# A change to a kernel

A Trainium2 kernel in Tile for eight cores. Each change is traced through the code before it is run; then its result is given, and at the end why.

## The inputs

From the reference program:

~~~python
kernel_name = 'mk_adaln_d1_jaxref_r8_9bf67d'
~~~

The reference program's inputs, by name, type and shape, before any split over the cores:

~~~text
L0_attn_x: bfloat16 [4, 256, 256]
L0_attn_Wq: bfloat16 [256, 256]
L0_attn_bq: bfloat16 [256]
L0_attn_Wk: bfloat16 [256, 256]
L0_attn_bk: bfloat16 [256]
L0_attn_Wv: bfloat16 [256, 256]
L0_attn_bv: bfloat16 [256]
L0_attn_Wo: bfloat16 [256, 256]
L0_attn_bo: bfloat16 [256]
L0_ffn_gate_kernel: bfloat16 [256, 8]
L0_ffn_w0_kernel: bfloat16 [8, 256, 512]
L0_ffn_w1_kernel: bfloat16 [8, 256, 512]
L0_ffn_wo_kernel: bfloat16 [8, 512, 256]
L0_c: bfloat16 [4, 256]
L0_wmod: bfloat16 [256, 1536]
~~~

## The kernel

This version passes the check below.

~~~python
import concourse.bass as bass
from concourse import mybir
from concourse.libnrt import (
    PhysicalAddress,
    get_dma_mask_from_physical,
    logical_to_physical_core_id,
)
AF = mybir.ActivationFunctionType
ALU = mybir.AluOpType
AX = mybir.AxisListType
ET = mybir.EngineType
BF = mybir.dt.bfloat16
F32 = mybir.dt.float32
N_EXPERTS = 8
BANK = 2048
def input_shard_spec():
    batch = ("core_a", "core_b")
    return {"L0_attn_x": (batch, None, None), "L0_c": (batch, None)}
def kernel(tc, ins, outs):
    nc = tc.nc
    with (
        tc.sbuf_pool(name="sb", bufs=1) as sb,
        tc.psum_pool(name="ps", bufs=1) as ps,
        nc.allow_non_contiguous_dma(reason="bias and condition columns"),
        nc.allow_low_precision(reason="bf16 operands"),
    ):
        every = sb.tile([128, 8, 256], BF, name="every")
        with tc.manual_schedule(engines={ET.PE, ET.DVE, ET.Activation, ET.SP}):
            mine, spid = compute(tc, nc, sb, ps, ins, outs)
        gather(tc, nc, every, mine, spid, outs[0])
def gather(tc, nc, every, mine, spid, out):
    with tc.collective(replica_groups=[list(range(8))], shared_outs=[every[:]], sems=1) as cc:
        (recv,) = cc.sems
        for arm in tc.SwitchCoreId([ET.Pool], n=256):
            rank = arm.logical % 8
            me = int(arm) % 128
            core = lambda r: logical_to_physical_core_id(arm.logical - rank + r, arm.node_id_4, trn_type="TRN2")
            if rank == 0:
                cc.wait_entry_barrier(synchronizes=[])
                total = sum(bin(get_dma_mask_from_physical(core(r), me)).count("1") for r in range(1, 8))
                cc.wait_inc(recv, total, acquire=[every[:]])
            else:
                pa = PhysicalAddress.from_phys(core(0))
                cc.remote_dma(
                    every[:, rank, :], mine[:], remote_sem=recv, pid=pa.pnc, routing_id=pa.rid,
                    dma_engine_mask=get_dma_mask_from_physical(me, core(0)),
                )
    o_view = out.rearrange("b (h p) d -> p (b h) d", p=128)
    nc.scalar.dma_start(out=o_view[:, 0, :], in_=mine[:])
    nc.sync.dma_start(out=o_view[:, 1:8, :], in_=every[:, 1:8, :], cond=spid == 0)
def compute(tc, nc, sb, ps, ins, outs):
    pe, dve, act, pool = nc.tensor, nc.vector, nc.scalar, nc.gpsimd
    def bank(name, shape, b, dtype=F32):
        return ps.tile(shape, dtype, name=name, offset=b * BANK)
    def tile(name, shape, dtype=BF):
        return sb.tile(shape, dtype, name=name)
    x, c, wmod = ins["L0_attn_x"], ins["L0_c"], ins["L0_wmod"]
    x_sb = tile("x_sb", [128, 2, 256])
    nc.sync.dma_start(out=x_sb[:], in_=x[0].rearrange("(t p) d -> p t d", p=128))
    cT = tile("cT", [128, 2])
    act.dma_start(out=cT[:], in_=c[0].rearrange("(k p) -> p k", p=128))
    wm = tile("wm", [128, 2, 1536])
    wm_src = wmod.rearrange("(k p) n -> p k n", p=128)
    act.dma_start(out=wm[:, :, 0:512], in_=wm_src[:, :, 0:512])
    def load_w(name):
        t = tile("w" + name, [128, 2, 256])
        nc.sync.dma_start(out=t[:], in_=ins["L0_attn_W" + name].rearrange("(k p) n -> p k n", p=128))
        return t
    brow = tile("brow", [1, 3, 256])
    def load_b(i, name):
        nc.sync.dma_start(out=brow[:, i, :], in_=ins["L0_attn_b" + name][:].unsqueeze(0))
    wq = load_w("q")
    wk = load_w("k")
    load_b(0, "q")
    load_b(1, "k")
    wv = load_w("v")
    nc.sync.dma_start(out=wm[:, :, 512:1536], in_=wm_src[:, :, 512:1536])
    wo = load_w("o")
    load_b(2, "v")
    bo_bc = tile("bo_bc", [128, 256])
    nc.sync.dma_start(out=bo_bc[:], in_=ins["L0_attn_bo"][:].unsqueeze(0).broadcast_to([128, 256]))
    gate = tile("gate", [128, 2, 8])
    nc.sync.dma_start(out=gate[:], in_=ins["L0_ffn_gate_kernel"].rearrange("(k p) n -> p k n", p=128))
    spid = nc.sync.partition_id()
    x_own = tile("x_own", [128, 256])
    nc.sync.dma_start(out=x_own[:], in_=x[0, bass.ds((spid % 2) * 128, 128), :])
    w0s, w1s, wos = [], [], []
    for e in range(N_EXPERTS):
        for lst, n, k, m in ((w0s, "w0", 2, 512), (w1s, "w1", 2, 512), (wos, "wo", 4, 256)):
            t = tile(f"{n}_{e}", [128, k, m])
            nc.sync.dma_start(out=t[:], in_=ins[f"L0_ffn_{n}_kernel"][e].rearrange("(k p) n -> p k n", p=128))
            lst.append(t)
    warm = tile("warm", [128, 512])
    dve.memset(warm[:], 0.0)
    wq_pad = tile("wq_pad", [128, 2, 16, 32])
    wk_pad = tile("wk_pad", [128, 2, 16, 32])
    bpad = tile("bpad", [1, 2, 16, 32])
    mpad = tile("mpad", [128, 4, 2, 4, 32])
    v_sb = tile("v_sb", [128, 2, 16, 17])
    one = tile("one", [1, 1])
    dve.memset(one[:], 1.0)
    dve.memset(bpad[:], 0.0)
    dve.memset(bpad[:, 1, :, 16:17], 1.0)
    dve.memset(wq_pad[:], 0.0)
    dve.memset(wk_pad[:], 0.0)
    mhalf = tile("mhalf", [128, 1], F32)
    eps = tile("eps", [128, 1], F32)
    pool.memset(mhalf[:], -0.5)
    pool.memset(eps[:], 1e-5)
    ident = tile("ident", [128, 128])
    pool.memset(ident[:], 1.0)
    pool.affine_select(
        out=ident[:], in_=ident[:], compare_op=ALU.is_equal, fill=0.0, base=0,
        pattern=[[-1, 128]], channel_multiplier=1,
    )
    row0 = tile("row0", [128, 128])
    pool.memset(row0[:], 0.0)
    pool.memset(row0[0:1, :], 1.0)
    iota8 = tile("iota8", [128, 8], F32)
    for e in range(8):
        pool.memset(iota8[:, e : e + 1], float(e))
    pool.memset(mpad[:], 0.0)
    pool.memset(v_sb[:, :, :, 16:17], 1.0)
    def warm_up(b, n, cols=512):
        w_ps = bank("warm_ps", [128, 512], b)
        for _ in range(n):
            pe.matmul(w_ps[:, 0:cols], warm[:, 0:128], warm[:, 0:cols], start=True, stop=True)
    warm_up(7, 8)
    cth = tile("cth", [128, 2], F32)
    csg = tile("csg", [128, 2], F32)
    sc = tile("sc", [128, 2])
    act.activation(cth[:], cT[:], AF.Tanh, scale=0.5)
    st1 = tile("st1", [128, 2, 6], F32)
    mv1 = tile("mv1", [128, 2, 2], F32)
    ve1 = tile("ve1", [128, 2], F32)
    rs1 = tile("rs1", [128, 2], F32)
    for t in range(2):
        dve.bn_stats(st1[:, t, :], x_sb[:, t, :])
        dve.bn_aggr(mv1[:, t, :], st1[:, t, :])
        dve.tensor_scalar_add(ve1[:, t : t + 1], mv1[:, t, 1:2], 1e-5)
        pool.tensor_tensor(rs1[:, t : t + 1], ve1[:, t : t + 1], mhalf[:], op=ALU.pow)
        if t == 0:
            dve.tensor_scalar(csg[:], cth[:], 0.5, 0.5, op0=ALU.mult, op1=ALU.add)
            dve.tensor_mul(sc[:], csg[:], cT[:])
    modT_ps = bank("modT_ps", [128, 20], 0)
    def mod_cols(js):
        for j in js:
            for k in range(2):
                pe.matmul(modT_ps[:, j : j + 1], wm[:, k, j * 128 : j * 128 + 128], sc[:, k : k + 1], start=k == 0, stop=k == 1)
    mod_cols(range(4))
    modT = tile("modT", [128, 10], F32)
    xn = tile("xn", [128, 2, 256])
    for t in range(2):
        dve.tensor_scalar(xn[:, t, :], x_sb[:, t, :], mv1[:, t, 0:1], rs1[:, t : t + 1], op0=ALU.subtract, op1=ALU.mult)
    dve.tensor_copy(modT[:, 0:2], modT_ps[:, 0:2])
    dve.tensor_scalar_add(modT[:, 2:4], modT_ps[:, 2:4], 1.0)
    dve.tensor_copy(wq_pad[:, :, :, 0:16], wq[:].rearrange("p k (h j) -> p k h j", j=16))
    dve.tensor_copy(wk_pad[:, :, :, 0:16], wk[:].rearrange("p k (h j) -> p k h j", j=16))
    hT = tile("hT", [128, 2, 256])
    hT_ps = [bank(f"hT_ps{k}", [128, 256], 2 + k, BF) for k in range(2)]
    for t in range(2):
        for k in range(2):
            pe.transpose(hT_ps[k][:, t * 128 : t * 128 + 128], xn[:, t, k * 128 : k * 128 + 128], ident[:])
    warm_up(7, 1, 256)
    act.activation(hT[:, 1, :], hT_ps[1][:], AF.Identity, scale=modT[:, 3:4], bias=modT[:, 1:2])
    dve.tensor_scalar(hT[:, 0, :], hT_ps[0][:], modT[:, 2:3], modT[:, 0:1], op0=ALU.mult, op1=ALU.add)
    dve.tensor_copy(bpad[:, :, :, 0:16], brow[:, 0:2, :].rearrange("o b (h j) -> o b h j", j=16))
    for b in range(2):
        for ch in range(4):
            col = 10 + b * 4 + ch
            pe.matmul(modT_ps[:, col : col + 1], bpad[:, b, ch * 4 : ch * 4 + 4, :].rearrange("o h j -> o (h j)"), one[:], start=True, stop=True)
    bcol = tile("bcol", [128, 10], F32)
    dve.tensor_copy(bcol[:, 0:8], modT_ps[:, 10:18])
    ppid = pe.partition_id()
    own = bass.ds((ppid % 2) * 128, 128)
    q_ps = bank("q_ps", [128, 4, 128], 4)
    k_ps = bank("k_ps", [128, 4, 256], 5)
    v_ps = bank("v_ps", [128, 2, 256], 1)
    q_sb = tile("q_sb", [128, 4, 128])
    k_sb = tile("k_sb", [128, 4, 256])
    def head_cols(w, k, ch):
        return w[:, k, ch * 4 : ch * 4 + 4, :].rearrange("p h j -> p (h j)")
    for ch in range(4):
        for k in range(2):
            pe.matmul(k_ps[:, ch, :], head_cols(wk_pad, k, ch), hT[:, k, :], start=k == 0, stop=k == 1)
        for k in range(2):
            pe.matmul(q_ps[:, ch, :], head_cols(wq_pad, k, ch), hT[:, k, own], start=k == 0, stop=k == 1)
        act.activation(q_sb[:, ch, :], q_ps[:, ch, :], AF.Identity, bias=bcol[:, ch : ch + 1])
        if ch < 3:
            dve.tensor_scalar_add(k_sb[:, ch, :], k_ps[:, ch, :], bcol[:, 4 + ch : 5 + ch])
        else:
            act.activation(k_sb[:, ch, :], k_ps[:, ch, :], AF.Identity, bias=bcol[:, 4 + ch : 5 + ch])
    sc_bc = tile("sc_bc", [128, 2, 128])
    pool.tensor_copy(sc_bc[:], sc[:].unsqueeze(2).broadcast_to([128, 2, 128]))
    g_ps = bank("g_ps", [128, 2, 256], 7)
    graw = tile("graw", [128, 2, 256], F32)
    for t in range(2):
        for k in range(2):
            pe.matmul(v_ps[:, t, :], hT[:, k, t * 128 : t * 128 + 128], wv[:, k, :], start=k == 0, stop=k == 1)
    act.copy(v_sb[:, :, :, 0:16], v_ps[:].rearrange("p t (h j) -> p t h j", j=16))
    for i, j in enumerate((2, 5)):
        for k in range(2):
            pe.matmul(g_ps[:, i, :], sc_bc[:, k, :], wm[:, k, j * 256 : j * 256 + 256], start=k == 0, stop=k == 1)
    act.copy(graw[:], g_ps[:])
    mod_cols(range(6, 10))
    for k in range(2):
        pe.matmul(modT_ps[:, 18 + k : 19 + k], brow[:, 2, k * 128 : k * 128 + 128], one[:], start=True, stop=True)
    act.copy(modT[:, 6:8], modT_ps[:, 6:8])
    act.add(modT[:, 8:10], modT_ps[:, 8:10], 1.0)
    act.copy(bcol[:, 8:10], modT_ps[:, 18:20])
    gs = tile("gs", [128, 2, 256], F32)
    gt = tile("gt", [128, 2, 256], F32)
    g = tile("g", [128, 2, 256], F32)
    wo_ga = tile("wo_ga", [128, 2, 256])
    bo_ga = tile("bo_ga", [128, 256])
    w2_last = tile("w2_last", [128, 4, 256])
    for i in range(2):
        pool.tensor_scalar(gs[:, i, :], graw[:, i, :], 0.0, 0.5, op0=ALU.is_ge, op1=ALU.subtract)
        pool.tensor_mul(gt[:, i, :], graw[:, i, :], gs[:, i, :])
        pool.tensor_scalar(gt[:, i, :], gt[:, i, :], 0.125, 4.0, op0=ALU.max, op1=ALU.mult)
        pool.tensor_mul(g[:, i, :], gt[:, i, :], gs[:, i, :])
        if i == 0:
            pool.tensor_mul(wo_ga[:], wo[:], g[:, 0, :].unsqueeze(1).broadcast_to([128, 2, 256]))
            pool.tensor_mul(bo_ga[:], bo_bc[:], g[:, 0, :])
        else:
            pool.tensor_mul(w2_last[:], wos[-1][:], g[:, 1, :].unsqueeze(1).broadcast_to([128, 4, 256]))
    gb = g[:, 1, :]
    s_ps = [bank(f"s_ps{i}", [128, 2, 2, 256], 2 * i) for i in range(4)]
    for u in range(2):
        for j in range(2):
            ch = 2 * u + j
            for gr in range(4):
                r = slice(32 * gr, 32 * gr + 32)
                pe.matmul(s_ps[2 * u + gr // 2][:, gr % 2, j, :], q_sb[r, ch, :], k_sb[r, ch, :], start=True, stop=True)
    qm = tile("qm", [128, 4, 128])
    pT = tile("pT", [128, 4, 2, 2, 2, 128])
    att = tile("att", [128, 2, 128])
    attT = tile("attT", [128, 2, 128])
    rsum = tile("rsum", [128, 4, 2, 2], F32)
    def row_max(i):
        s = i % 2
        m_out = mpad[:, i, :, 2 * s : 2 * s + 2, 16].rearrange("p j g -> p g j")
        dve.tensor_reduce(m_out, s_ps[i][:], axis=AX.X, op=ALU.max, negate=True)
    def probs(i):
        u, s = i // 2, i % 2
        m_ps = bank(f"m_ps{i}", [128, 2, 128], 2 * i)
        pe.matmul(m_ps[:], ident[:], q_sb[:, 2 * u : 2 * u + 2, :], start=True, stop=False, skip_group_check=True)
        for j in range(2):
            pe.matmul(m_ps[:, j, :], mpad[:, i, j].rearrange("p h j -> p (h j)"), ident[:], start=False, stop=True, skip_group_check=True)
        half = slice(64 * s, 64 * s + 64)
        act.copy(qm[half, 2 * u : 2 * u + 2, :], m_ps[half])
        st = bank(f"st_ps{i}", [128, 2, 2, 2, 128], 2 * i)
        for j in range(2):
            ch = 2 * u + j
            for kc in range(2):
                for gg in range(2):
                    gr = 2 * s + gg
                    r = slice(32 * gr, 32 * gr + 32)
                    pe.matmul(st[:, gg, j, kc, :], k_sb[r, ch, kc * 128 : kc * 128 + 128], qm[r, ch, :], start=True, stop=True)
        act.activation(pT[:, i], st[:], AF.Exp, scale=1.0 / 16.0)
    o_ps = {}
    def weighted(i):
        u, s = i // 2, i % 2
        o_ps[i] = bank(f"o_ps{i}", [128, 2, 2, 17], 2 * i)
        for j in range(2):
            for gg in range(2):
                h = (2 * u + j) * 4 + 2 * s + gg
                for kc in range(2):
                    pe.matmul(o_ps[i][:, j, gg, :], pT[:, i, gg, j, kc, :], v_sb[:, kc, h, :], start=kc == 0, stop=kc == 1)
    def normalize(i):
        u, s = i // 2, i % 2
        dve.reciprocal(rsum[:, i], o_ps[i][:, :, :, 16])
        a = att[:, u, :].rearrange("p (j s g d) -> p j s g d", j=2, s=2, g=2)[:, :, s]
        dve.tensor_mul(a, o_ps[i][:, :, :, 0:16], rsum[:, i].unsqueeze(3).broadcast_to([128, 2, 2, 16]))
    def att_transpose(u):
        t_ps = bank(f"t_ps{u}", [128, 128], 4 * u + 1, BF)
        pe.transpose(t_ps[:], att[:, u, :], ident[:])
        dve.tensor_scalar_add(attT[:, u, :], t_ps[:], bcol[:, 8 + u : 9 + u])
    for i in range(4):
        row_max(i)
    probs(0)
    probs(1)
    weighted(0)
    normalize(0)
    probs(2)
    weighted(1)
    normalize(1)
    probs(3)
    att_transpose(0)
    x1 = bank("x1", [128, 256], 3)
    pe.matmul(x1[:], ident[:], x_own[:], start=True, stop=False)
    pe.matmul(x1[:], row0[:], bo_ga[:], start=False, stop=False)
    pe.matmul(x1[:], attT[:, 0, :], wo_ga[:, 0, :], start=False, stop=False)
    weighted(2)
    normalize(2)
    weighted(3)
    normalize(3)
    att_transpose(1)
    pe.matmul(x1[:], attT[:, 1, :], wo_ga[:, 1, :], start=False, stop=True)
    st2 = tile("st2", [128, 6], F32)
    mv2 = tile("mv2", [128, 2], F32)
    rs2 = tile("rs2", [128, 1], F32)
    dve.bn_stats(st2[:], x1[:])
    dve.bn_aggr(mv2[:], st2[:])
    act.activation(rs2[:], mv2[:, 1:2], AF.Sqrt, bias=eps[:])
    junk = tile("junk", [128, 1], F32)
    act.activation(junk[:], rs2[:], AF.Silu)
    dve.reciprocal(rs2[:], rs2[:])
    xn2 = tile("xn2", [128, 256])
    h2T = tile("h2T", [128, 2, 128])
    for k in range(2):
        dve.tensor_scalar(xn2[:, k * 128 : k * 128 + 128], x1[:, k * 128 : k * 128 + 128], mv2[:, 0:1], rs2[:], op0=ALU.subtract, op1=ALU.mult)
    for k in range(2):
        h2_ps = bank(f"h2_ps{k}", [128, 128], 2 * k, BF)
        pe.transpose(h2_ps[:], xn2[:, k * 128 : k * 128 + 128], ident[:])
        dve.tensor_scalar(h2T[:, k, :], h2_ps[:], modT[:, 8 + k : 9 + k], modT[:, 6 + k : 7 + k], op0=ALU.mult, op1=ALU.add)
    x1_sb = tile("x1_sb", [128, 256], F32)
    act.copy(x1_sb[:], x1[:])
    h_banks = ((4, 5), (6, 7), (2, 3))
    its = {}
    hs = {}
    def hidden(e):
        b0, b1 = h_banks[e % 3]
        h0 = bank(f"h0_{e}", [128, 4, 128], b0)
        h1 = bank(f"h1_{e}", [128, 4, 128], b1)
        hs[e] = h0, h1
        for h, ws in ((h0, w0s), (h1, w1s)):
            for m in range(4):
                for k in range(2):
                    pe.matmul(h[:, m, :], ws[e][:, k, m * 128 : m * 128 + 128], h2T[:, k, :], start=k == 0, stop=k == 1)
    def gated(e):
        h0, h1 = hs[e]
        s0 = tile(f"s0_{e % 3}", [128, 4, 128])
        its[e] = tile(f"it_{e % 3}", [128, 4, 128])
        act.activation(s0[:], h0[:], AF.Silu)
        dve.tensor_mul(its[e][:], s0[:], h1[:])
    acc = tile("acc", [128, 256], F32)
    cw = tile("cw", [128, 8], F32)
    mine = tile("mine", [128, 256])
    def combine(e):
        y = bank(f"y_{e}", [128, 256], e % 2)
        w2 = w2_last if e == N_EXPERTS - 1 else wos[e]
        for m in range(4):
            pe.matmul(y[:], its[e][:, m, :], w2[:, m, :], start=m == 0, stop=m == 3)
        if e == 0:
            dve.tensor_scalar_mul(acc[:], y[:], cw[:, 0:1])
        elif e < N_EXPERTS - 1:
            dve.scalar_tensor_tensor(acc[:], y[:], cw[:, e : e + 1], acc[:], op0=ALU.mult, op1=ALU.add)
        else:
            dve.scalar_tensor_tensor(mine[:], y[:], cw[:, e : e + 1], acc[:], op0=ALU.mult, op1=ALU.add)
    def routing():
        l_ps = bank("l_ps", [128, 8], 1)
        for k in range(2):
            pe.matmul(l_ps[:], h2T[:, k, :], gate[:, k, :], start=k == 0, stop=k == 1)
        lg = tile("lg", [128, 8], F32)
        top = tile("top", [128, 8], F32)
        idx = tile("idx", [128, 8], mybir.dt.uint32)
        idf = tile("idf", [128, 2], F32)
        dl = tile("dl", [128, 1], F32)
        th = tile("th", [128, 1], F32)
        w12 = tile("w12", [128, 2], F32)
        cw2 = tile("cw2", [128, 8], F32)
        dve.tensor_copy(lg[:], l_ps[:])
        dve.max(top[:], lg[:])
        dve.tensor_sub(dl[:], top[:, 0:1], top[:, 1:2])
        act.activation(th[:], dl[:], AF.Tanh, scale=0.5)
        dve.max_index(idx[:], top[:], lg[:])
        dve.tensor_copy(idf[:], idx[:, 0:2])
        dve.tensor_scalar(w12[:, 0:1], th[:], 0.5, 0.5, op0=ALU.mult, op1=ALU.add)
        dve.tensor_scalar(w12[:, 1:2], th[:], -0.5, 0.5, op0=ALU.mult, op1=ALU.add)
        dve.tensor_scalar(cw[:], iota8[:], idf[:, 0:1], w12[:, 0:1], op0=ALU.is_equal, op1=ALU.mult)
        dve.tensor_scalar(cw2[:], iota8[:], idf[:, 1:2], w12[:, 1:2], op0=ALU.is_equal, op1=ALU.mult)
        dve.tensor_add(cw[:], cw[:], cw2[:])
    hidden(0)
    routing()
    gated(0)
    hidden(1)
    gated(1)
    for e in range(2, N_EXPERTS):
        hidden(e)
        gated(e)
        combine(e - 2)
    combine(N_EXPERTS - 2)
    dve.tensor_mul(acc[:], acc[:], gb)
    dve.tensor_add(acc[:], acc[:], x1_sb[:])
    combine(N_EXPERTS - 1)
    return mine, spid
~~~

## The check

Each version is built for the chip and then run in the instruction-level simulator with its race detector on. The run must end, and the outputs must be finite and agree with the reference within bounds. A version can fail by a data race, a semaphore race, a deadlock, NaN or inf, wrong values, a read of memory that it has not written, or a refusal by the build. The simulator fills memory that was never written with NaN and refuses most reads of bytes that still belong to an earlier tile. Tile gives a tile its slot at its first write; tiles of one tag take their slots in the order in which the code first writes them, while other ready work may be reordered; a deadlock over slots is found when the kernel is built. The race detector takes semaphore waits and drains, with what follows from them, as order. Queue order serves between TensorE's matmuls and transposes, except in the row-tile case below; on another engine it does not order a compute instruction's write after an earlier compute instruction's read, whatever the distance. It also counts as data races, when nothing orders them, two engines on one PSUM bank and 32-partition quadrant, reads included; two matmuls from different row tiles of one tiling mode into one bank and quadrant; and two Pool instructions in which different Q7 cores both read or both write the same 16 partitions, the cores being counted from each operand's start partition. A wait on an engine's compute instruction covers its earlier compute instructions. Most reads of SBUF or PSUM bytes last written under another tensor's name are refused, padding included.

## Change 1, to the kernel above

~~~diff
--- before.py
+++ after.py
@@ -25,7 +25,7 @@
         nc.allow_low_precision(reason="bf16 operands"),
     ):
         every = sb.tile([128, 8, 256], BF, name="every")
-        with tc.manual_schedule(engines={ET.PE, ET.DVE, ET.Activation, ET.SP}):
+        with tc.manual_schedule(engines={ET.PE, ET.DVE, ET.Activation, ET.SP, ET.Pool}):
             mine, spid = compute(tc, nc, sb, ps, ins, outs)
         gather(tc, nc, every, mine, spid, outs[0])
 def gather(tc, nc, every, mine, spid, out):
@@ -48,6 +48,9 @@
     o_view = out.rearrange("b (h p) d -> p (b h) d", p=128)
     nc.scalar.dma_start(out=o_view[:, 0, :], in_=mine[:])
     nc.sync.dma_start(out=o_view[:, 1:8, :], in_=every[:, 1:8, :], cond=spid == 0)
+def rsqrt(dve, pool, out, var, tmp, mhalf):
+    dve.tensor_scalar_add(tmp, var, 1e-5)
+    pool.tensor_tensor(out, tmp, mhalf, op=ALU.pow)
 def compute(tc, nc, sb, ps, ins, outs):
     pe, dve, act, pool = nc.tensor, nc.vector, nc.scalar, nc.gpsimd
     def bank(name, shape, b, dtype=F32):
@@ -61,177 +64,172 @@
     act.dma_start(out=cT[:], in_=c[0].rearrange("(k p) -> p k", p=128))
     wm = tile("wm", [128, 2, 1536])
     wm_src = wmod.rearrange("(k p) n -> p k n", p=128)
-    act.dma_start(out=wm[:, :, 0:512], in_=wm_src[:, :, 0:512])
+    def load_mod(lo, hi):
+        nc.sync.dma_start(out=wm[:, :, lo:hi], in_=wm_src[:, :, lo:hi])
     def load_w(name):
         t = tile("w" + name, [128, 2, 256])
         nc.sync.dma_start(out=t[:], in_=ins["L0_attn_W" + name].rearrange("(k p) n -> p k n", p=128))
         return t
-    brow = tile("brow", [1, 3, 256])
+    bpad = tile("bpad", [1, 2, 16, 32])
+    brow = tile("brow", [1, 2, 256])
+    def load_bpad(i, name):
+        nc.sync.dma_start(out=bpad[:, i, :, 0:16], in_=ins["L0_attn_b" + name].rearrange("(h j) -> h j", j=16).unsqueeze(0))
     def load_b(i, name):
         nc.sync.dma_start(out=brow[:, i, :], in_=ins["L0_attn_b" + name][:].unsqueeze(0))
-    wq = load_w("q")
-    wk = load_w("k")
-    load_b(0, "q")
-    load_b(1, "k")
-    wv = load_w("v")
-    nc.sync.dma_start(out=wm[:, :, 512:1536], in_=wm_src[:, :, 512:1536])
-    wo = load_w("o")
-    load_b(2, "v")
-    bo_bc = tile("bo_bc", [128, 256])
-    nc.sync.dma_start(out=bo_bc[:], in_=ins["L0_attn_bo"][:].unsqueeze(0).broadcast_to([128, 256]))
-    gate = tile("gate", [128, 2, 8])
-    nc.sync.dma_start(out=gate[:], in_=ins["L0_ffn_gate_kernel"].rearrange("(k p) n -> p k n", p=128))
-    spid = nc.sync.partition_id()
-    x_own = tile("x_own", [128, 256])
-    nc.sync.dma_start(out=x_own[:], in_=x[0, bass.ds((spid % 2) * 128, 128), :])
-    w0s, w1s, wos = [], [], []
-    for e in range(N_EXPERTS):
-        for lst, n, k, m in ((w0s, "w0", 2, 512), (w1s, "w1", 2, 512), (wos, "wo", 4, 256)):
-            t = tile(f"{n}_{e}", [128, k, m])
-            nc.sync.dma_start(out=t[:], in_=ins[f"L0_ffn_{n}_kernel"][e].rearrange("(k p) n -> p k n", p=128))
-            lst.append(t)
     warm = tile("warm", [128, 512])
     dve.memset(warm[:], 0.0)
     wq_pad = tile("wq_pad", [128, 2, 16, 32])
     wk_pad = tile("wk_pad", [128, 2, 16, 32])
-    bpad = tile("bpad", [1, 2, 16, 32])
     mpad = tile("mpad", [128, 4, 2, 4, 32])
     v_sb = tile("v_sb", [128, 2, 16, 17])
-    one = tile("one", [1, 1])
+    one = tile("one", [1, 128])
+    dve.memset(bpad[:, :, :, 16:32], 0.0)
+    dve.memset(bpad[:, 1, :, 16:17], 1.0)
     dve.memset(one[:], 1.0)
-    dve.memset(bpad[:], 0.0)
-    dve.memset(bpad[:, 1, :, 16:17], 1.0)
+    dve.memset(wk_pad[:], 0.0)
     dve.memset(wq_pad[:], 0.0)
-    dve.memset(wk_pad[:], 0.0)
-    mhalf = tile("mhalf", [128, 1], F32)
-    eps = tile("eps", [128, 1], F32)
+    mhalf = tile("mhalf", [128, 2], F32)
+    onef = tile("onef", [128, 1], F32)
     pool.memset(mhalf[:], -0.5)
-    pool.memset(eps[:], 1e-5)
+    pool.memset(onef[:], 1.0)
     ident = tile("ident", [128, 128])
     pool.memset(ident[:], 1.0)
     pool.affine_select(
         out=ident[:], in_=ident[:], compare_op=ALU.is_equal, fill=0.0, base=0,
         pattern=[[-1, 128]], channel_multiplier=1,
     )
-    row0 = tile("row0", [128, 128])
-    pool.memset(row0[:], 0.0)
-    pool.memset(row0[0:1, :], 1.0)
-    iota8 = tile("iota8", [128, 8], F32)
-    for e in range(8):
-        pool.memset(iota8[:, e : e + 1], float(e))
     pool.memset(mpad[:], 0.0)
     pool.memset(v_sb[:, :, :, 16:17], 1.0)
+    ppid = pe.partition_id()
+    load_mod(0, 512)
+    wk = load_w("k")
+    wq = load_w("q")
+    load_bpad(1, "k")
+    load_bpad(0, "q")
+    wv = load_w("v")
+    load_mod(512, 768)
+    wo = load_w("o")
+    load_b(0, "v")
+    load_b(1, "o")
+    load_mod(768, 1536)
+    gate = tile("gate", [128, 2, 8])
+    nc.sync.dma_start(out=gate[:], in_=ins["L0_ffn_gate_kernel"].rearrange("(k p) n -> p k n", p=128))
+    w0s, w1s, wos = ([tile(f"{n}_{e}", [128, k, m]) for e in range(N_EXPERTS)] for n, k, m in (("w0", 2, 512), ("w1", 2, 512), ("wo", 4, 256)))
+    def load_e(n, t, e):
+        nc.sync.dma_start(out=t[e][:], in_=ins[f"L0_ffn_{n}_kernel"][e].rearrange("(k p) n -> p k n", p=128))
+    for e in range(N_EXPERTS):
+        load_e("w0", w0s, e)
+        load_e("w1", w1s, e)
+        if e < N_EXPERTS - 2:
+            load_e("wo", wos, e)
+        if e in (1, 2):
+            load_e("wo", wos, N_EXPERTS - 3 + e)
+    spid = nc.sync.partition_id()
     def warm_up(b, n, cols=512):
-        w_ps = bank("warm_ps", [128, 512], b)
+        w_ps = bank(f"warm_ps{b}", [128, 512], b)
         for _ in range(n):
             pe.matmul(w_ps[:, 0:cols], warm[:, 0:128], warm[:, 0:cols], start=True, stop=True)
-    warm_up(7, 8)
+    warm_up(7, 6)
     cth = tile("cth", [128, 2], F32)
-    csg = tile("csg", [128, 2], F32)
     sc = tile("sc", [128, 2])
     act.activation(cth[:], cT[:], AF.Tanh, scale=0.5)
     st1 = tile("st1", [128, 2, 6], F32)
     mv1 = tile("mv1", [128, 2, 2], F32)
+    rs1 = tile("rs1", [128, 2], F32)
     ve1 = tile("ve1", [128, 2], F32)
-    rs1 = tile("rs1", [128, 2], F32)
     for t in range(2):
         dve.bn_stats(st1[:, t, :], x_sb[:, t, :])
+    for t in range(2):
         dve.bn_aggr(mv1[:, t, :], st1[:, t, :])
-        dve.tensor_scalar_add(ve1[:, t : t + 1], mv1[:, t, 1:2], 1e-5)
-        pool.tensor_tensor(rs1[:, t : t + 1], ve1[:, t : t + 1], mhalf[:], op=ALU.pow)
-        if t == 0:
-            dve.tensor_scalar(csg[:], cth[:], 0.5, 0.5, op0=ALU.mult, op1=ALU.add)
-            dve.tensor_mul(sc[:], csg[:], cT[:])
-    modT_ps = bank("modT_ps", [128, 20], 0)
-    def mod_cols(js):
-        for j in js:
+    rsqrt(dve, pool, rs1[:], mv1[:, :, 1], ve1[:], mhalf[:, 0:2])
+    dve.scalar_tensor_tensor(sc[:], cth[:], 1.0, cT[:], op0=ALU.add, op1=ALU.mult)
+    xc = tile("xc", [128, 2, 256])
+    dg = tile("dg", [128, 2, 128])
+    for t in range(2):
+        dve.tensor_scalar(xc[:, t, :], x_sb[:, t, :], mv1[:, t, 0:1], None, op0=ALU.subtract)
+    for t in range(2):
+        dve.tensor_scalar(dg[:, t, :], ident[:], rs1[:, t : t + 1], None, op0=ALU.mult)
+    sc_bc = tile("sc_bc", [128, 2, 128])
+    pool.tensor_copy(sc_bc[:], sc[:].unsqueeze(2).broadcast_to([128, 2, 128]))
+    modT_ps = bank("modT_ps", [128, 14], 0)
+    def mod_cols(dst, j0, j1):
+        for j in range(j0, j1):
             for k in range(2):
-                pe.matmul(modT_ps[:, j : j + 1], wm[:, k, j * 128 : j * 128 + 128], sc[:, k : k + 1], start=k == 0, stop=k == 1)
-    mod_cols(range(4))
-    modT = tile("modT", [128, 10], F32)
-    xn = tile("xn", [128, 2, 256])
-    for t in range(2):
-        dve.tensor_scalar(xn[:, t, :], x_sb[:, t, :], mv1[:, t, 0:1], rs1[:, t : t + 1], op0=ALU.subtract, op1=ALU.mult)
-    dve.tensor_copy(modT[:, 0:2], modT_ps[:, 0:2])
-    dve.tensor_scalar_add(modT[:, 2:4], modT_ps[:, 2:4], 1.0)
+                pe.matmul(dst[:, j - j0 : j - j0 + 1], wm[:, k, j * 128 : j * 128 + 128], sc[:, k : k + 1], start=k == 0, stop=k == 1)
+    mod_cols(modT_ps, 0, 4)
+    modT = tile("modT", [128, 8], F32)
+    act.mul(modT[:, 0:2], modT_ps[:, 0:2], 0.5)
+    act.activation(modT[:, 2:4], modT_ps[:, 2:4], AF.Identity, scale=0.5, bias=onef[:])
+    dve.tensor_copy(wk_pad[:, :, :, 0:16], wk[:].rearrange("p k (h j) -> p k h j", j=16))
     dve.tensor_copy(wq_pad[:, :, :, 0:16], wq[:].rearrange("p k (h j) -> p k h j", j=16))
-    dve.tensor_copy(wk_pad[:, :, :, 0:16], wk[:].rearrange("p k (h j) -> p k h j", j=16))
+    warm_up(7, 1)
     hT = tile("hT", [128, 2, 256])
-    hT_ps = [bank(f"hT_ps{k}", [128, 256], 2 + k, BF) for k in range(2)]
-    for t in range(2):
-        for k in range(2):
-            pe.transpose(hT_ps[k][:, t * 128 : t * 128 + 128], xn[:, t, k * 128 : k * 128 + 128], ident[:])
-    warm_up(7, 1, 256)
+    hT_ps = [bank(f"hT_ps{k}", [128, 256], 2 + k) for k in range(2)]
+    for t in range(2):
+        for k in (1, 0):
+            pe.matmul(hT_ps[k][:, t * 128 : t * 128 + 128], xc[:, t, k * 128 : k * 128 + 128], dg[:, t, :], start=True, stop=True)
     act.activation(hT[:, 1, :], hT_ps[1][:], AF.Identity, scale=modT[:, 3:4], bias=modT[:, 1:2])
     dve.tensor_scalar(hT[:, 0, :], hT_ps[0][:], modT[:, 2:3], modT[:, 0:1], op0=ALU.mult, op1=ALU.add)
-    dve.tensor_copy(bpad[:, :, :, 0:16], brow[:, 0:2, :].rearrange("o b (h j) -> o b h j", j=16))
     for b in range(2):
         for ch in range(4):
-            col = 10 + b * 4 + ch
-            pe.matmul(modT_ps[:, col : col + 1], bpad[:, b, ch * 4 : ch * 4 + 4, :].rearrange("o h j -> o (h j)"), one[:], start=True, stop=True)
+            col = 4 + b * 4 + ch
+            pe.matmul(modT_ps[:, col : col + 1], bpad[:, b, ch * 4 : ch * 4 + 4, :].rearrange("o h j -> o (h j)"), one[:, 0:1], start=True, stop=True)
     bcol = tile("bcol", [128, 10], F32)
-    dve.tensor_copy(bcol[:, 0:8], modT_ps[:, 10:18])
-    ppid = pe.partition_id()
+    dve.tensor_copy(bcol[:, 0:8], modT_ps[:, 4:12])
     own = bass.ds((ppid % 2) * 128, 128)
-    q_ps = bank("q_ps", [128, 4, 128], 4)
-    k_ps = bank("k_ps", [128, 4, 256], 5)
-    v_ps = bank("v_ps", [128, 2, 256], 1)
+    q_ps = bank("q_ps", [128, 4, 128], 1)
+    k_ps = [bank(f"k_ps{ch}", [128, 256], 4 + ch) for ch in range(4)]
     q_sb = tile("q_sb", [128, 4, 128])
     k_sb = tile("k_sb", [128, 4, 256])
     def head_cols(w, k, ch):
         return w[:, k, ch * 4 : ch * 4 + 4, :].rearrange("p h j -> p (h j)")
-    for ch in range(4):
-        for k in range(2):
-            pe.matmul(k_ps[:, ch, :], head_cols(wk_pad, k, ch), hT[:, k, :], start=k == 0, stop=k == 1)
-        for k in range(2):
-            pe.matmul(q_ps[:, ch, :], head_cols(wq_pad, k, ch), hT[:, k, own], start=k == 0, stop=k == 1)
-        act.activation(q_sb[:, ch, :], q_ps[:, ch, :], AF.Identity, bias=bcol[:, ch : ch + 1])
-        if ch < 3:
-            dve.tensor_scalar_add(k_sb[:, ch, :], k_ps[:, ch, :], bcol[:, 4 + ch : 5 + ch])
-        else:
-            act.activation(k_sb[:, ch, :], k_ps[:, ch, :], AF.Identity, bias=bcol[:, 4 + ch : 5 + ch])
-    sc_bc = tile("sc_bc", [128, 2, 128])
-    pool.tensor_copy(sc_bc[:], sc[:].unsqueeze(2).broadcast_to([128, 2, 128]))
-    g_ps = bank("g_ps", [128, 2, 256], 7)
-    graw = tile("graw", [128, 2, 256], F32)
+    for u in range(2):
+        chs = (2 * u, 2 * u + 1)
+        for ch in chs:
+            for k in range(2):
+                pe.matmul(q_ps[:, ch, :], head_cols(wq_pad, k, ch), hT[:, k, own], start=k == 0, stop=k == 1)
+        for ch in chs:
+            for k in range(2):
+                pe.matmul(k_ps[ch][:], head_cols(wk_pad, k, ch), hT[:, k, :], start=k == 0, stop=k == 1)
+        for ch in chs:
+            if u == 0:
+                dve.tensor_scalar_add(k_sb[:, ch, :], k_ps[ch][:], bcol[:, 4 + ch : 5 + ch])
+            act.activation(q_sb[:, ch, :], q_ps[:, ch, :], AF.Identity, bias=bcol[:, ch : ch + 1])
+    for ch in (2, 3):
+        act.activation(k_sb[:, ch, :], k_ps[ch][:], AF.Identity, bias=bcol[:, 4 + ch : 5 + ch])
+    s_ps = [bank(f"s_ps{i}", [128, 2, 2, 256], 2 * i) for i in range(4)]
+    def scores(u):
+        for j in range(2):
+            ch = 2 * u + j
+            for gr in (0, 2, 3, 1):
+                r = slice(32 * gr, 32 * gr + 32)
+                pe.matmul(s_ps[2 * u + gr // 2][:, gr % 2, j, :], q_sb[r, ch, :], k_sb[r, ch, :], start=True, stop=True)
+    scores(0)
+    v_ps = bank("v_ps", [128, 2, 256], 4)
     for t in range(2):
         for k in range(2):
             pe.matmul(v_ps[:, t, :], hT[:, k, t * 128 : t * 128 + 128], wv[:, k, :], start=k == 0, stop=k == 1)
     act.copy(v_sb[:, :, :, 0:16], v_ps[:].rearrange("p t (h j) -> p t h j", j=16))
-    for i, j in enumerate((2, 5)):
-        for k in range(2):
-            pe.matmul(g_ps[:, i, :], sc_bc[:, k, :], wm[:, k, j * 256 : j * 256 + 256], start=k == 0, stop=k == 1)
-    act.copy(graw[:], g_ps[:])
-    mod_cols(range(6, 10))
-    for k in range(2):
-        pe.matmul(modT_ps[:, 18 + k : 19 + k], brow[:, 2, k * 128 : k * 128 + 128], one[:], start=True, stop=True)
-    act.copy(modT[:, 6:8], modT_ps[:, 6:8])
-    act.add(modT[:, 8:10], modT_ps[:, 8:10], 1.0)
-    act.copy(bcol[:, 8:10], modT_ps[:, 18:20])
+    graw = tile("graw", [128, 2, 256], F32)
     gs = tile("gs", [128, 2, 256], F32)
     gt = tile("gt", [128, 2, 256], F32)
     g = tile("g", [128, 2, 256], F32)
     wo_ga = tile("wo_ga", [128, 2, 256])
-    bo_ga = tile("bo_ga", [128, 256])
-    w2_last = tile("w2_last", [128, 4, 256])
-    for i in range(2):
+    bo_ga = tile("bo_ga", [1, 256])
+    def gate_cols(g_ps, j):
+        for k in range(2):
+            pe.matmul(g_ps, sc_bc[:, k, :], wm[:, k, j * 256 : j * 256 + 256], start=k == 0, stop=k == 1)
+    def clamp(i):
         pool.tensor_scalar(gs[:, i, :], graw[:, i, :], 0.0, 0.5, op0=ALU.is_ge, op1=ALU.subtract)
         pool.tensor_mul(gt[:, i, :], graw[:, i, :], gs[:, i, :])
         pool.tensor_scalar(gt[:, i, :], gt[:, i, :], 0.125, 4.0, op0=ALU.max, op1=ALU.mult)
         pool.tensor_mul(g[:, i, :], gt[:, i, :], gs[:, i, :])
-        if i == 0:
-            pool.tensor_mul(wo_ga[:], wo[:], g[:, 0, :].unsqueeze(1).broadcast_to([128, 2, 256]))
-            pool.tensor_mul(bo_ga[:], bo_bc[:], g[:, 0, :])
-        else:
-            pool.tensor_mul(w2_last[:], wos[-1][:], g[:, 1, :].unsqueeze(1).broadcast_to([128, 4, 256]))
-    gb = g[:, 1, :]
-    s_ps = [bank(f"s_ps{i}", [128, 2, 2, 256], 2 * i) for i in range(4)]
-    for u in range(2):
-        for j in range(2):
-            ch = 2 * u + j
-            for gr in range(4):
-                r = slice(32 * gr, 32 * gr + 32)
-                pe.matmul(s_ps[2 * u + gr // 2][:, gr % 2, j, :], q_sb[r, ch, :], k_sb[r, ch, :], start=True, stop=True)
+    ga_ps = bank("ga_ps", [128, 256], 5)
+    gate_cols(ga_ps[:], 2)
+    act.mul(graw[:, 0, :], ga_ps[:], 0.5)
+    clamp(0)
+    pool.tensor_mul(wo_ga[:], wo[:], g[:, 0, :].unsqueeze(1).broadcast_to([128, 2, 256]))
+    pool.tensor_mul(bo_ga[:], brow[:, 1, :], g[0:1, 0, :])
     qm = tile("qm", [128, 4, 128])
     pT = tile("pT", [128, 4, 2, 2, 2, 128])
     att = tile("att", [128, 2, 128])
@@ -241,7 +239,7 @@
         s = i % 2
         m_out = mpad[:, i, :, 2 * s : 2 * s + 2, 16].rearrange("p j g -> p g j")
         dve.tensor_reduce(m_out, s_ps[i][:], axis=AX.X, op=ALU.max, negate=True)
-    def probs(i):
+    def shift(i):
         u, s = i // 2, i % 2
         m_ps = bank(f"m_ps{i}", [128, 2, 128], 2 * i)
         pe.matmul(m_ps[:], ident[:], q_sb[:, 2 * u : 2 * u + 2, :], start=True, stop=False, skip_group_check=True)
@@ -249,6 +247,8 @@
             pe.matmul(m_ps[:, j, :], mpad[:, i, j].rearrange("p h j -> p (h j)"), ident[:], start=False, stop=True, skip_group_check=True)
         half = slice(64 * s, 64 * s + 64)
         act.copy(qm[half, 2 * u : 2 * u + 2, :], m_ps[half])
+    def shifted(i):
+        u, s = i // 2, i % 2
         st = bank(f"st_ps{i}", [128, 2, 2, 2, 128], 2 * i)
         for j in range(2):
             ch = 2 * u + j
@@ -257,6 +257,8 @@
                     gr = 2 * s + gg
                     r = slice(32 * gr, 32 * gr + 32)
                     pe.matmul(st[:, gg, j, kc, :], k_sb[r, ch, kc * 128 : kc * 128 + 128], qm[r, ch, :], start=True, stop=True)
+        return st
+    def probs(i, st):
         act.activation(pT[:, i], st[:], AF.Exp, scale=1.0 / 16.0)
     o_ps = {}
     def weighted(i):
@@ -273,49 +275,80 @@
         a = att[:, u, :].rearrange("p (j s g d) -> p j s g d", j=2, s=2, g=2)[:, :, s]
         dve.tensor_mul(a, o_ps[i][:, :, :, 0:16], rsum[:, i].unsqueeze(3).broadcast_to([128, 2, 2, 16]))
     def att_transpose(u):
-        t_ps = bank(f"t_ps{u}", [128, 128], 4 * u + 1, BF)
+        t_ps = bank(f"t_ps{u}", [128, 128], 4 * u, BF)
         pe.transpose(t_ps[:], att[:, u, :], ident[:])
         dve.tensor_scalar_add(attT[:, u, :], t_ps[:], bcol[:, 8 + u : 9 + u])
     for i in range(4):
         row_max(i)
-    probs(0)
-    probs(1)
+    shift(0)
+    scores(1)
+    st0 = shifted(0)
+    shift(1)
+    probs(0, st0)
+    st1_ = shifted(1)
     weighted(0)
+    late = bank("late", [128, 262], 1)
+    mod_cols(late[:, 256:260], 6, 10)
+    for k in range(2):
+        pe.matmul(late[:, 260 + k : 261 + k], brow[:, 0, k * 128 : k * 128 + 128], one[:, 0:1], start=True, stop=True)
+    gate_cols(late[:, 0:256], 5)
+    shift(2)
+    probs(1, st1_)
+    st2_ = shifted(2)
+    x1 = bank("x1", [128, 256], 3)
+    weighted(1)
+    pe.matmul(x1[:], ident[:], x_sb[:, bass.ds(ppid % 2, 1), :].rearrange("p o d -> p (o d)"), start=True, stop=False)
+    shift(3)
+    probs(2, st2_)
+    st3_ = shifted(3)
+    probs(3, st3_)
     normalize(0)
-    probs(2)
-    weighted(1)
     normalize(1)
-    probs(3)
+    dve.tensor_copy(bcol[:, 8:10], late[:, 260:262])
     att_transpose(0)
-    x1 = bank("x1", [128, 256], 3)
-    pe.matmul(x1[:], ident[:], x_own[:], start=True, stop=False)
-    pe.matmul(x1[:], row0[:], bo_ga[:], start=False, stop=False)
-    pe.matmul(x1[:], attT[:, 0, :], wo_ga[:, 0, :], start=False, stop=False)
+    dve.tensor_scalar_mul(modT[:, 4:6], late[:, 256:258], 0.5)
+    dve.tensor_scalar(modT[:, 6:8], late[:, 258:260], 0.5, 1.0, op0=ALU.mult, op1=ALU.add)
+    dve.tensor_scalar_mul(graw[:, 1, :], late[:, 0:256], 0.5)
     weighted(2)
     normalize(2)
+    pe.matmul(x1[:], one[:], bo_ga[:], start=False, stop=False)
+    pe.matmul(x1[:], attT[:, 0, :], wo_ga[:, 0, :], start=False, stop=False)
+    warm_up(5, 2)
     weighted(3)
     normalize(3)
     att_transpose(1)
     pe.matmul(x1[:], attT[:, 1, :], wo_ga[:, 1, :], start=False, stop=True)
+    clamp(1)
     st2 = tile("st2", [128, 6], F32)
     mv2 = tile("mv2", [128, 2], F32)
+    ve2 = tile("ve2", [128, 1], F32)
     rs2 = tile("rs2", [128, 1], F32)
     dve.bn_stats(st2[:], x1[:])
     dve.bn_aggr(mv2[:], st2[:])
-    act.activation(rs2[:], mv2[:, 1:2], AF.Sqrt, bias=eps[:])
+    rsqrt(dve, pool, rs2[:], mv2[:, 1:2], ve2[:], mhalf[:, 0:1])
     junk = tile("junk", [128, 1], F32)
-    act.activation(junk[:], rs2[:], AF.Silu)
-    dve.reciprocal(rs2[:], rs2[:])
-    xn2 = tile("xn2", [128, 256])
+    act.activation(junk[:], onef[:], AF.Silu)
+    xc2 = tile("xc2", [128, 256])
+    dg2 = tile("dg2", [128, 128])
     h2T = tile("h2T", [128, 2, 128])
-    for k in range(2):
-        dve.tensor_scalar(xn2[:, k * 128 : k * 128 + 128], x1[:, k * 128 : k * 128 + 128], mv2[:, 0:1], rs2[:], op0=ALU.subtract, op1=ALU.mult)
-    for k in range(2):
-        h2_ps = bank(f"h2_ps{k}", [128, 128], 2 * k, BF)
-        pe.transpose(h2_ps[:], xn2[:, k * 128 : k * 128 + 128], ident[:])
-        dve.tensor_scalar(h2T[:, k, :], h2_ps[:], modT[:, 8 + k : 9 + k], modT[:, 6 + k : 7 + k], op0=ALU.mult, op1=ALU.add)
+    dve.tensor_scalar(xc2[:], x1[:], mv2[:, 0:1], None, op0=ALU.subtract)
+    dve.tensor_scalar(dg2[:], ident[:], rs2[:], None, op0=ALU.mult)
+    warm_up(5, 5)
+    h2_ps = [bank(f"h2_ps{k}", [128, 128], 2 * k) for k in range(2)]
+    for k in (1, 0):
+        pe.matmul(h2_ps[k][:], xc2[:, k * 128 : k * 128 + 128], dg2[:], start=True, stop=True)
+    act.activation(h2T[:, 1, :], h2_ps[1][:], AF.Identity, scale=modT[:, 7:8], bias=modT[:, 5:6])
+    dve.tensor_scalar(h2T[:, 0, :], h2_ps[0][:], modT[:, 6:7], modT[:, 4:5], op0=ALU.mult, op1=ALU.add)
     x1_sb = tile("x1_sb", [128, 256], F32)
     act.copy(x1_sb[:], x1[:])
+    gb = g[:, 1, :]
+    w2g = []
+    for e in (N_EXPERTS - 2, N_EXPERTS - 1):
+        w2g.append(tile(f"w2g_{e}", [128, 4, 256]))
+        pool.tensor_mul(w2g[-1][:], wos[e][:], gb.unsqueeze(1).broadcast_to([128, 4, 256]))
+    iota8 = tile("iota8", [128, 8], F32)
+    for e in range(8):
+        dve.memset(iota8[:, e : e + 1], float(e))
     h_banks = ((4, 5), (6, 7), (2, 3))
     its = {}
     hs = {}
@@ -339,7 +372,7 @@
     mine = tile("mine", [128, 256])
     def combine(e):
         y = bank(f"y_{e}", [128, 256], e % 2)
-        w2 = w2_last if e == N_EXPERTS - 1 else wos[e]
+        w2 = w2g[e - N_EXPERTS + 2] if e >= N_EXPERTS - 2 else wos[e]
         for m in range(4):
             pe.matmul(y[:], its[e][:, m, :], w2[:, m, :], start=m == 0, stop=m == 3)
         if e == 0:
@@ -380,8 +413,8 @@
         hidden(e)
         gated(e)
         combine(e - 2)
-    combine(N_EXPERTS - 2)
     dve.tensor_mul(acc[:], acc[:], gb)
     dve.tensor_add(acc[:], acc[:], x1_sb[:])
+    combine(N_EXPERTS - 2)
     combine(N_EXPERTS - 1)
     return mine, spid
~~~

### Trace

1. The diff in order.
- `manual_schedule` gains `ET.Pool`.
- New helper `rsqrt`: a DVE add, then a Pool `pow`.
- Loads: `load_mod` splits `wm` on SP. `load_bpad` puts the q and k biases straight into `bpad[:, i, :, 0:16]`. `brow` shrinks to [1,2,256]. `bo_bc`, `x_own` and `row0` go. Expert loads are reordered.
- Constants: `one` becomes [1,128], `mhalf` [128,2], `onef` replaces `eps`. `bpad` memsets cover only columns 16:32.
- First norm: `xc` times diagonal `dg` by matmul replaces the scaled transposes. `sc` is now twice silu, with 0.5 folded in later.
- Banks: `q_ps` to 1, `k_ps[ch]` to 4+ch, `v_ps` to 4, `ga_ps` in 5, `late` in 1, `t_ps{u}` to 4u, `warm_ps{b}` in 7 and 5.
- Scores become `scores(u)`, called as `scores(0)` early and `scores(1)` after `shift(0)`. `probs` splits into `shift`, `shifted` and `probs`.
- Second norm: `rsqrt`, `xc2`, `dg2`. Tail: `w2g` for experts 6 and 7, the `acc` scaling moved ahead of `combine(6)`, `iota8` on DVE.

2. `bpad`: is any column unwritten before the bias matmuls? `load_bpad(1,"k")` and `load_bpad(0,"q")` write 0:16 of both rows, `dve.memset(bpad[:, :, :, 16:32], 0.0)` writes the rest, and the memset of 16:17 of row 1 follows on the same tile. All 32 columns have a writer under that name.

3. Scaling by two: `sc = (cth + 1.0) * cT` equals 2·silu(c), since silu is c·(0.5·tanh(c/2)+0.5). The shift columns take `act.mul(..., 0.5)`, the scale columns `scale=0.5, bias=onef`, `graw` takes 0.5 in both halves, and `modT[:, 4:8]` takes 0.5 from `late`. The values agree.

4. First norm on PE: `xc.T @ diag(rs1)` gives the transposed normalized rows, in F32 PSUM, [128,256] = 1 KiB per bank 2 and 3. The operand shapes [128,128] x [128,128] are legal. `rs1` is [128,2] and `mv1[:, :, 1]` is [128,2], matching `mhalf[:, 0:2]`. Pool touches only SBUF here.

5. Projections: `k_ps[0..3]` occupy banks 4..7, 1 KiB each, `q_ps` fills bank 1 (4·128·4 = 2 KiB), and `modT_ps` is in bank 0. `bcol[:, 0:8]` is copied from `modT_ps[:, 4:12]` before any score. All eight q and k evacuations stand in the code before `scores(0)`.

6. `scores(u)`, run by hand. `s_ps[i]` is [128,2,2,256] F32, 4 KiB, banks 2i and 2i+1. The destination is `s_ps[2 * u + gr // 2][:, gr % 2, j, :]`.
- u=0: gr 0 goes to bank 0, gr 2 to bank 2, gr 3 to bank 3, gr 1 to bank 1. Only `s_ps[0]` and `s_ps[1]` are written.
- u=1: banks 4, 6, 7, 5. Only `s_ps[2]` and `s_ps[3]` are written.
Do two row tiles share a bank? Each gr keeps its own bank and j only picks a 1 KiB half, so no.

7. Between the two calls, banks 4 and 5 change hands: `v_ps` ([128,2,256], all 2 KiB) writes bank 4 and is read by `act.copy(v_sb...)`, and `ga_ps` writes the first 1 KiB of bank 5. Banks 6 and 7 last hold `k_ps2` and `k_ps3` in their first 1 KiB. In bank 7 the upper 1 KiB is from `warm_ps7`; bank 6's upper half has no earlier writer in this kernel.

8. Who reads `s_ps[2]` and `s_ps[3]`? The unchanged loop is `for i in range(4): row_max(i)`, and `row_max` does `dve.tensor_reduce(m_out, s_ps[i][:], ...)`. After it come `shift(0)` and only then `scores(1)`.
- i=0: reads banks 0 and 1, written by `scores(0)`.
- i=1: reads banks 2 and 3, also written.
- i=2: reads all of banks 4 and 5 as `s_ps2`. No instruction before it in the code has written that tile.
- i=3: the same with banks 6 and 7.
In the earlier version both u trips stood before this loop; the hunk moved the second one past it.

9. Could dependency tracking turn this around, so that DVE waits for `scores(1)`? Dependencies come from the access history in trace order: the matmuls of `scores(1)`, traced after the reduce, get a write-after-read edge on it, not the reverse. The block is a manual schedule that names DVE and PE, so nothing printed moves `row_max(2)` past a later writer. The read therefore meets `v_ps2`-style foreign bytes: `v_ps` over bank 4, `ga_ps` and `k_ps1` over bank 5. A read of bytes last written under another tensor's name is refused. For i=3 part of bank 6 is also unwritten.

10. If it ran on, the result would be a wrong shift in `mpad[:, 2]` and `mpad[:, 3]`, but the refusal comes first. Whether the builder itself complains about a tile read ahead of its first write, which is where a slot is given, is not shown by the printed lines.

11. Remaining places, briefly.
- `late` (262·4 = 1048 bytes) in bank 1 is written after `probs(0, st0)` reads `st_ps0`. Its groups are opened and closed one after another; the Trainium skill's page on PSUM says a `first_mm` clears bits and not data, so finished columns survive.
- `x1` opens in bank 3 after `probs(1, st1_)`, and `o_ps1` uses bank 2, so the open group is not cleared.
- `warm_up(5, 2)` uses bank 5 after `probs(2, st2_)` has read `st_ps2`; `o_ps2` and `t_ps1` sit in bank 4.
- `bo_ga` is [1,256], fed by `one[:]` [1,128] as the stationary operand: it adds the bias row to all 128 rows.
- Expert loads: `wo` 0..5 in the loop, 6 at e=1, 7 at e=2; none is missing.
- Tail: `acc` is scaled by `gb` after experts 0..5, and experts 6 and 7 use `w2g[0]` and `w2g[1]`. Each contribution gets the gate once.

12. Weighing: one fault was found, certain on every schedule, since DVE's `row_max(2)` and `row_max(3)` precede the only writer of their source in the code. It is met midway through attention, ahead of anything in the tail. The forecast is a refused read of bytes that belong to another tile. A build-time complaint about the same read is the lesser possibility.

Verdict before the run: it reads memory that it has not written, or goes out of bounds (chance of passing: 4 in 100).

### Result

The version failed with a data race.

~~~text
concourse.bass_interp.WorkerRaceCondition: Worker process crashed during simulation: 1 (exit code 1), 2 (exit code 1), 3 (exit code 1), 4 (exit code 1), 5 (exit code 1), 6 (exit code 1), 7 (exit code 1), 8 (exit code 1)
Worker 1 raised bass_rust.PsumBankConflict: PSUM bank conflict (core 0): DVE READ(s_ps2_297) and the earlier PE WRITE(v_ps_307) both use PSUM bank 4, partitions 0-31, and nothing orders them: the earlier instruction is PE instruction #110 and engine DVE is only synchronized with PE instructions through #102. Two engines may not access one 2048-byte PSUM bank within the same 32-partition quadrant at the same time, reads included and whether or not their bytes overlap (here partitions 0-127 on PE and 0-127 on DVE): the bank is one single-ported RAM per partition and the hardware does not arbitra [cut]
Prior Instruction I-311 :  PE Matmult out=[dt.float32@v_ps_307_set+256:[[512, 128], [1, 256]]] in=[dt.bfloat16@wv_140_set+256:[[512, 128], [1, 256]], dt.bfloat16@hT_245_set+384:[[512, 128], [1, 128]]] start_tensor_calc=False stop_tensor_calc=True tile_size=(128, 128) tile_position=(0, 0) ldweights=False  update:S[PE_88]+=4 layer=timed_kernel
Current Instruction I-336 : DVE TensorReduce out=[dt.bfloat16@mpad_114_set+528:[[1024, 128], [32, 2], [128, 2]]] in=[dt.float32@s_ps2_297_set:[[1024, 128], [256, 4], [1, 256]]] op=AluOpType.max axis=AxisListType.X negate=True  update:S[DVE_88]+=2 layer=timed_kernel
Prior Instruction Traceback:
File "kernel.py", line 29, in kernel
mine, spid = compute(tc, nc, sb, ps, ins, outs)
File "kernel.py", line 211, in compute
~~~

## Trying a fix

Step 8 found it: `row_max(2)` is DVE I-336, reading `s_ps2_297` in bank 4 before `scores(1)` writes it. PE I-311 is `v_ps_307`, instruction #110; DVE is synchronized through #102 only. Reducing groups 2 and 3 after `scores(1)` supplies data and order, and keeps the deferral.

~~~diff
--- before.py
+++ after.py
@@ -279,8 +279,10 @@
         pe.transpose(t_ps[:], att[:, u, :], ident[:])
         dve.tensor_scalar_add(attT[:, u, :], t_ps[:], bcol[:, 8 + u : 9 + u])
-    for i in range(4):
+    for i in range(2):
         row_max(i)
     shift(0)
     scores(1)
+    for i in range(2, 4):
+        row_max(i)
     st0 = shifted(0)
     shift(1)
~~~

`scores(1)` waits for ACT to leave banks 4 to 7, and the two later reductions wait for its matmuls. They fill all of `s_ps2` and `s_ps3`, and `shift(2)` still comes later, so no wait closes a cycle. What remains is a fault the stop hid: the one-row matmul accumulated into `x1`, the rounding of the bf16 diagonals, or the new tail. The bank recount found none, so passing is likely. Chance of passing: 83 in 100.

The patched version passed the check.

The pass confirms the cause and shows that the deferred `scores(1)` can stay; the patched version was not run on a chip. The patch cures the fault: the two later reductions now wait for the matmuls that write their tiles, with no order beyond that need. It gives up no part of the change. The one-row matmul into `x1`, the bf16 diagonals and the new tail ran in this pass, but none was tested alone. No other printed place needs mending.

## Why change 1 failed

Two rules decide the case, both from the check's text and the trace's step 9: dependencies follow the access history in code order, and two engines on one PSUM bank and 32-partition quadrant race unless something orders them. A reduce placed ahead of its tile's writer has no write of that tile to wait for. For tiles placed by offset that overlap, Tile orders each first write after the last use of the tiles written earlier on its bytes; a read that precedes its tile's first write gets no such wait. In the first kernel both u trips of the score loop stood before the `row_max` loop, and the wait for those matmuls also covered earlier TensorE work in the bank.

A chip would be harmed too. The Trainium skill's PSUM page says the hardware does not arbitrate such a collision, and colliding reads mostly return wrong data. Even without overlap in time, the reduce would read bytes that are not its scores.

The trace in hindsight. Steps 8 and 9 found the misplaced reads and named `v_ps` in bank 4. Step 9 failed on the kind of failure. The rule it cites, "A read of bytes last written under another tensor's name is refused.", is true of most such reads, this reduce's included, but it took that check to be the one met first. It had just argued that no dependency makes DVE wait for `scores(1)`, but did not ask what makes DVE wait for `v_ps`. Nothing does, and the race rule for one PSUM bank and quadrant, applied to `pe.matmul(v_ps[:, t, :], ...)` against `row_max(2)`, gives the reported pair.

Step 10's "the refusal comes first" is false for the same reason, and step 12's "refused read" and the verdict repeat the error.

Step 9 also undercounts unwritten bytes: `k_ps[1]` and `ga_ps` each cover only the same first 1 KiB of bank 5, so that bank's upper 1 KiB has no earlier writer either, as with bank 6. For the same reason the lower 1 KiB was last written by `ga_ps` alone, not by `ga_ps` and `k_ps1`.

To carry over. When a producer call is moved later past a loop that reads all its tiles, run each trip against its writer; where the read has none and lies in PSUM, check first whether another engine's last access to that bank and 32-partition quadrant is ordered with it, since the checker counts an unordered pair as a data race.
